# Handshake between the gather, vector and matrix engines in the general edge path, with a cleanup of unused lines in the GPS layer kernel

A Trainium2 kernel in raw Bass, reviewed for correctness before it was run.

## The reference

~~~python
import numpy as np
import jax
import jax.numpy as jnp
def _softmax(x, axis=-1):
    return jax.nn.softmax(x, axis=axis)
def _gelu(x):
    return jax.nn.gelu(x, approximate=True)
def _silu(x):
    return jax.nn.silu(x)
def _sigmoid(x):
    return jax.nn.sigmoid(x)
def _layernorm(x, axis=-1, eps=1e-05):
    m = jnp.mean(x, axis=axis, keepdims=True)
    v = jnp.var(x, axis=axis, keepdims=True)
    return (x - m) / jnp.sqrt(v + eps)
def _scatter_add(tgt, idx, src, axis=0):
    return tgt.at[idx].add(src)
def _segment_sum(src, seg, n):
    return jax.ops.segment_sum(src, seg, n)
kernel_name = 'mk_gps_d1_gnn_r8_8a821f'
def setup_inputs(seed: int=0):
    np.random.seed(seed)
    _w = jnp.asarray
    def _rec_inputs():
        import jax
        import jax.numpy as jnp
        _gk = jax.random.key(seed)
        x = -0.0003713 + 1 * jax.random.normal(jax.random.fold_in(_gk, 1), (6250, 256), jnp.float32)
        src = jax.random.randint(jax.random.fold_in(_gk, 2), (100000,), 0, 6250, jnp.int32)
        dst = jax.random.randint(jax.random.fold_in(_gk, 3), (100000,), 0, 6250, jnp.int32)
        _o = jnp.argsort(dst, stable=True)
        src = src[_o]
        dst = dst[_o]
        edge_type_16 = jax.random.randint(jax.random.fold_in(_gk, 12), (100000,), 0, 16, jnp.int32)
        edge_weight1 = jax.random.uniform(jax.random.fold_in(_gk, 13), (100000, 1), jnp.float32, 0.0, 1)
        return (x, src, dst, edge_type_16, edge_weight1)
    x, src, dst, edge_type_16, edge_weight1 = _rec_inputs()
    def _L0_gnn_setup():
        import jax, jax.numpy as jnp
        import numpy as np
        N_NODES = 6250
        N_EDGES = 100000
        NUM_RELS = 16
        FEAT = 256
        OUT = 256
        key = jax.random.key(seed)
        ks = jax.random.split(key, 7)
        h = jax.random.normal(ks[0], (N_NODES, FEAT), dtype=jnp.float32)
        norm = jax.random.uniform(ks[1], (N_EDGES, 1), dtype=jnp.float32)
        weight = jax.random.normal(ks[2], (NUM_RELS, FEAT, OUT), dtype=jnp.float32) * 0.05
        gate_weight = jax.random.normal(ks[3], (NUM_RELS, FEAT, 1), dtype=jnp.float32) * 0.05
        src = jax.random.randint(ks[4], (N_EDGES,), 0, N_NODES)
        dst = jax.random.randint(ks[5], (N_EDGES,), 0, N_NODES)
        rel_type = jax.random.randint(ks[6], (N_EDGES,), 0, NUM_RELS)
        return {'h': h, 'norm': norm, 'weight': weight, 'gate_weight': gate_weight, 'src': src, 'dst': dst, 'rel_type': rel_type}
    _L0_gnn_all = _L0_gnn_setup()
    _L0_gnn_in = {k: v for k, v in _L0_gnn_all.items() if k in ('weight', 'gate_weight')}
    del _L0_gnn_all
    def _L0_mix_setup():
        import jax, jax.numpy as jnp
        import numpy as np
        HEADS = 8
        DIM_HEAD = 64
        EPS = 1e-05
        def _inst_norm(t):
            mu = jnp.mean(t, axis=-1, keepdims=True)
            var = jnp.var(t, axis=-1, keepdims=True)
            return (t - mu) / jnp.sqrt(var + EPS)
        key = jax.random.key(seed)
        k1, k2, k3, k4 = jax.random.split(key, 4)
        b, n, dim = (4, 1024, 256)
        inner = HEADS * DIM_HEAD
        x = jax.random.normal(k1, (b, n, dim), dtype=jnp.float32)
        w_qkv = jax.random.normal(k2, (dim, 3 * inner), dtype=jnp.float32) * (1.0 / DIM_HEAD)
        w_out = jax.random.normal(k3, (inner, dim), dtype=jnp.float32) * dim ** (-0.5)
        b_out = jax.random.normal(k4, (dim,), dtype=jnp.float32) * 0.01
        return {'x': x, 'w_qkv': w_qkv, 'w_out': w_out, 'b_out': b_out}
    _L0_mix_all = _L0_mix_setup()
    _L0_mix_in = {k: v for k, v in _L0_mix_all.items() if k in ('w_qkv', 'w_out', 'b_out')}
    del _L0_mix_all
    def _L0_ffn_setup():
        import jax, jax.numpy as jnp
        import numpy as np
        NUM_EXPERTS = 8
        TOP_K = 2
        B, S, D = (8, 1024, 256)
        def _moe(tokens, router_w, w1, b1, w2, b2):
            N = tokens.shape[0]
            E = router_w.shape[0]
            logits = tokens.astype(jnp.float32) @ router_w.astype(jnp.float32).T
            probs = jax.nn.softmax(logits, axis=-1)
            rw, re = jax.lax.top_k(probs, TOP_K)
            if TOP_K > 1:
                rw = rw / jnp.maximum(rw.sum(-1, keepdims=True), 1e-12)
            rw = rw.astype(tokens.dtype)
            combine = jnp.zeros((N, E), tokens.dtype).at[jnp.arange(N)[:, None], re].set(rw)
            out = tokens
            for e in range(E):
                h = jax.nn.gelu(tokens @ w1[e] + b1[e], approximate=False)
                y = h @ w2[e] + b2[e]
                out = out + combine[:, e:e + 1] * y
            return out
        key = jax.random.key(seed)
        ks = jax.random.split(key, 4)
        scale = 1.0 / np.sqrt(D).astype(np.float32)
        return {'input_embeddings': jax.random.normal(ks[0], (B, S, D), jnp.float32), 'router_w': jax.random.normal(ks[1], (NUM_EXPERTS, D), jnp.float32) * scale, 'w1': jax.random.normal(ks[2], (NUM_EXPERTS, D, D), jnp.float32) * scale, 'b1': jnp.zeros((NUM_EXPERTS, D), jnp.float32), 'w2': jax.random.normal(ks[3], (NUM_EXPERTS, D, D), jnp.float32) * scale, 'b2': jnp.zeros((NUM_EXPERTS, D), jnp.float32)}
    _L0_ffn_all = _L0_ffn_setup()
    _L0_ffn_in = {k: v for k, v in _L0_ffn_all.items() if k in ('router_w', 'w1', 'b1', 'w2', 'b2')}
    del _L0_ffn_all
    return {'x': x, 'src': src, 'dst': dst, 'edge_type_16': edge_type_16, 'edge_weight1': edge_weight1, 'L0_gnn_weight': _L0_gnn_in['weight'], 'L0_gnn_gate_weight': _L0_gnn_in['gate_weight'], 'L0_mix_w_qkv': _L0_mix_in['w_qkv'], 'L0_mix_w_out': _L0_mix_in['w_out'], 'L0_mix_b_out': _L0_mix_in['b_out'], 'L0_ffn_router_w': _L0_ffn_in['router_w'], 'L0_ffn_w1': _L0_ffn_in['w1'], 'L0_ffn_b1': _L0_ffn_in['b1'], 'L0_ffn_w2': _L0_ffn_in['w2'], 'L0_ffn_b2': _L0_ffn_in['b2']}
def reference(x, src, dst, edge_type_16, edge_weight1, L0_gnn_weight, L0_gnn_gate_weight, L0_mix_w_qkv, L0_mix_w_out, L0_mix_b_out, L0_ffn_router_w, L0_ffn_w1, L0_ffn_b1, L0_ffn_w2, L0_ffn_b2):
    import jax
    import jax.numpy as jnp
    def _L0_gnn_ref(h, norm, weight, gate_weight, src, dst, rel_type):
        import jax, jax.numpy as jnp
        import numpy as np
        N_NODES = 6250
        N_EDGES = 100000
        NUM_RELS = 16
        FEAT = 256
        OUT = 256
        n_nodes = h.shape[0]
        all_msg = jnp.einsum('nf,rfo->rno', h, weight)
        msg = all_msg[rel_type, src] * norm
        all_gate = jnp.einsum('nf,rf->rn', h, gate_weight[..., 0])
        gate = jax.nn.sigmoid(all_gate[rel_type, src])[:, None]
        msg = msg * gate
        agg = jax.ops.segment_sum(msg, dst, num_segments=n_nodes)
        return jax.nn.relu(agg)
    def _L0_mix_ref(x, w_qkv, w_out, b_out):
        import jax, jax.numpy as jnp
        import numpy as np
        HEADS = 8
        DIM_HEAD = 64
        EPS = 1e-05
        def _inst_norm(t):
            mu = jnp.mean(t, axis=-1, keepdims=True)
            var = jnp.var(t, axis=-1, keepdims=True)
            return (t - mu) / jnp.sqrt(var + EPS)
        b, n, dim = x.shape
        qkv = x @ w_qkv
        q, k, v = jnp.split(qkv, 3, axis=-1)
        to_heads = lambda t: t.reshape(b, n, HEADS, DIM_HEAD).transpose(0, 2, 1, 3)
        q, k, v = (to_heads(q), to_heads(k), to_heads(v))
        k = _inst_norm(k)
        v = _inst_norm(v)
        dots = jnp.einsum('bhnd,bhne->bhde', k, v)
        out = jnp.einsum('bhnd,bhde->bhne', q, dots) * (1.0 / n)
        out = out.transpose(0, 2, 1, 3).reshape(b, n, HEADS * DIM_HEAD)
        return out @ w_out + b_out
    def _L0_ffn_ref(input_embeddings, router_w, w1, b1, w2, b2):
        import jax, jax.numpy as jnp
        import numpy as np
        NUM_EXPERTS = 8
        TOP_K = 2
        B, S, D = (8, 1024, 256)
        def _moe(tokens, router_w, w1, b1, w2, b2):
            N = tokens.shape[0]
            E = router_w.shape[0]
            logits = tokens.astype(jnp.float32) @ router_w.astype(jnp.float32).T
            probs = jax.nn.softmax(logits, axis=-1)
            rw, re = jax.lax.top_k(probs, TOP_K)
            if TOP_K > 1:
                rw = rw / jnp.maximum(rw.sum(-1, keepdims=True), 1e-12)
            rw = rw.astype(tokens.dtype)
            combine = jnp.zeros((N, E), tokens.dtype).at[jnp.arange(N)[:, None], re].set(rw)
            out = tokens
            for e in range(E):
                h = jax.nn.gelu(tokens @ w1[e] + b1[e], approximate=False)
                y = h @ w2[e] + b2[e]
                out = out + combine[:, e:e + 1] * y
            return out
        b, s, d = input_embeddings.shape
        tokens = input_embeddings.reshape(b * s, d)
        return _moe(tokens, router_w, w1, b1, w2, b2).reshape(b, s, d)
    xn = _layernorm(x, axis=-1)
    x = x + _L0_gnn_ref(xn, edge_weight1, L0_gnn_weight, L0_gnn_gate_weight, src, dst, edge_type_16) + _L0_mix_ref(xn[None], L0_mix_w_qkv, L0_mix_w_out, L0_mix_b_out)[0]
    x = x + _L0_ffn_ref(_layernorm(x, axis=-1)[None], L0_ffn_router_w, L0_ffn_w1, L0_ffn_b1, L0_ffn_w2, L0_ffn_b2)[0]
    return x
_drawn_inputs = setup_inputs
def setup_inputs(seed=0):
    import zlib
    import numpy as np
    out = dict(_drawn_inputs(seed))
    spreads = {'L0_ffn_b1': (0.0, 0.355), 'L0_ffn_b2': (0.0, 0.1)}
    factors = {'L0_mix_b_out': 3.867}
    for name, (base, spread) in spreads.items():
        noise = np.random.default_rng([zlib.crc32(name.encode()), seed]).standard_normal(out[name].shape)
        drawn = base * np.exp(spread * noise) if base else spread * noise
        out[name] = jnp.asarray(drawn.astype(out[name].dtype))
    for name, factor in factors.items():
        out[name] = (out[name] * factor).astype(out[name].dtype)
    return out
~~~

## The kernel before

This version passed the check below.

Parts that the change does not touch are left out, as marked.

~~~python
from contextlib import ExitStack
import concourse.bass as bass
from concourse import mybir
F32 = mybir.dt.float32
I32 = mybir.dt.int32
U32 = mybir.dt.uint32
ALU = mybir.AluOpType
ACT = mybir.ActivationFunctionType
AX = mybir.AxisListType
P = 128
EPS = 1e-5
BANK = 512
CHUNKS = 4
BATCH = CHUNKS * P
WINDOW = P
GROUP = 4
LAG = 3
BASES = 4
class Streams:
    def __init__(self, nc, ctx):
        self.nc, self.ctx = nc, ctx
        self.queue = {e: [] for e in ("sync", "scalar", "vector", "gpsimd", "tensor")}
        self.sems, self.value, self.seen = {}, {}, {}
    def sem(self, name):
        if name not in self.sems:
            self.sems[name] = self.ctx.enter_context(self.nc.semaphore("s_" + name))
            self.value[name] = 0
        return self.sems[name]
    def put(self, engine, step, make, after=(), by=1):
        waits = []
        for name, value in after:
            if self.seen.get((engine, name), 0) < value:
                self.seen[engine, name] = value
# ... lines 34 to 45 left out
        return step, self.value[step]
    def dma(self, step, out, in_, after=(), engine="sync"):
        return self.put(engine, step, lambda e: e.dma_start(out, in_), after, by=16)
def gps_layer(nc, x, src, dst, rel, norm, w_rel, w_gate, w_qkv, w_out, b_out, w_router, w1, b1, w2, b2, out):
    N, D = x.shape
    E = src.shape[0]
    R = w_rel.shape[0]
    X = w1.shape[0]
    INNER = w_out.shape[0]
    HEAD = 64
    KH = D // P
    PAIRS = INNER // P
    VK = 2 * INNER
    TILES = -(-N // P)
    LAST = N - (TILES - 1) * P
    GROUPS = -(-TILES // GROUP)
    BATCHES = -(-E // BATCH)
    TAIL = E - (BATCHES - 1) * BATCH
    BLOCK = (BATCHES - 97, 97)
    FIRST = (0, BLOCK[0])
    assert D == 2 * P and D % P == 0 and BLOCK[0] <= P and E % BATCH and R * D % BANK == 0
    NB = R * D // BANK
    PER = BANK // D
    AGG = TILES * P + WINDOW
    ctx = ExitStack()
    with ctx:
        S = Streams(nc, ctx)
        def sb(name, shape, dt=F32):
            return ctx.enter_context(nc.sbuf_tensor(name, shape, dt))
        bank = [ctx.enter_context(nc.psum_tensor(f"bank{i}", [P, BANK], F32)) for i in range(8)]
        table = nc.dram_tensor("messages", [N, R * D], F32, kind="Internal").ap()
        xnT_dram = nc.dram_tensor("xnT_scratch", [GROUPS, P, KH, GROUP * P], F32, kind="Internal").ap()
# ... lines 78 to 86 left out
        b1T = small[:, 64:64 + KH * X]
        idxT = sb("idxT", [P, CHUNKS, BATCHES], I32)
        dstT = sb("dstT", [P, CHUNKS, BATCHES])
        offT = sb("offT", [P, CHUNKS, BATCHES])
        nrmT = sb("nrmT", [P, CHUNKS, BATCHES])
        rows = sb("rows", [1, 6, BATCHES])
        basei = sb("basei", [1, BATCHES], I32)
        carrier = sb("carrier", [P, 1], I32)
        slowi = sb("slowi", [1, 1], I32)
# ... lines 96 to 100 left out
        ARENA = 23 * 1024 + 256
        arena = sb("arena", [P, ARENA])
        top = [0]
        def carve(*shape):
# ... lines 105 to 109 left out
            assert top[0] <= ARENA
            names = " ".join("abcd"[:len(shape)])
            return v.rearrange(f"p ({names}) -> p {names}", **dict(zip("abcd", shape))) if len(shape) > 1 else v
        w_s = carve(KH, R * D)
        wkv_s = carve(KH, VK)
# ... lines 115 to 136 left out
        LENT = 2 * PAIRS * D
        wqT, wout_s = (agg[:, KH - 1, AGG - LENT + i * PAIRS * D:AGG - LENT + (i + 1) * PAIRS * D].rearrange(
            "p (j o) -> p j o", j=PAIRS) for i in range(2))
        SLOTS = 6
        top[0] = 0
        msg = carve(SLOTS, CHUNKS, D)
        onehot = carve(2, CHUNKS, WINDOW)
        x_g = carve(2, GROUP, D)
        xnT_g = carve(2, KH, GROUP * P)
# ... lines 146 to 160 left out
        combT = carve(GROUP * P)
        dstG, nrmG, idxG = carve(CHUNKS), carve(CHUNKS), sb("idxG", [P, CHUNKS], I32)
        V = lambda step, make, after=(): S.put("vector", step, make, after)
        A = lambda step, make, after=(): S.put("scalar", step, make, after)
        T = lambda step, make, after=(): S.put("tensor", step, make, after)
        G = lambda step, make, after=(): S.put("gpsimd", step, make, after)
# ... lines 167 to 171 left out
        def load_x(t):
            after = [xn_made[t - 4]] if t >= 4 else []
            if tile_rows(t) < P:
                z = V("x_pad", lambda e: e.memset(x_ring[:, t % 4, :], 0.0), after)
                after = after + [z]
            n = tile_rows(t)
            x_loaded[t] = S.dma(f"x_load{t % 4}", x_ring[0:n, t % 4, :], x[t * P:t * P + n, :], after)
        xn_made = {}
        for t in range(3):
# ... lines 181 to 188 left out
        for a, t in zip((src, dst, rel, norm.rearrange("e a -> (e a)")), (src_i, dst_i, rel_i, nrm_f)):
            n0, n1 = BLOCK[0] * BATCH, (BATCHES - 1) * BATCH
            for o, i in ((t[0:BLOCK[0], 0, :], a[0:n0].rearrange("(b e) -> b e", e=BATCH)),
                         (t[0:BLOCK[1] - 1, 1, :], a[n0:n1].rearrange("(b e) -> b e", e=BATCH)),
# ... lines 193 to 258 left out
        def copy_turned(t):
            after = [turned[t]] + ([table_read[t - 3], xnT_stored[t - 3]] if t >= 3 else [])
            xnT_made[t] = A("xnT", lambda e: e.copy(xnT_ring[:, t % 3, :, :],
                                                    bank[6][:, 0:D].rearrange("p (h n) -> p h n", h=KH)), after)
            g, k = divmod(t, GROUP)
            xnT_stored[t] = S.dma(f"xnT_store{t % 3}", xnT_dram[g, :, :, k * P:(k + 1) * P],
# ... lines 265 to 272 left out
        def sigmoid(t):
            after = [gates_done[t]] + (evacuated[(t - 1) * NB - 2:(t - 1) * NB] if t >= 2 else [])
            gate_made[t] = A("gate", lambda e: e.activation(gate_ring[:, t % 2, :], bank[7][:, 0:R], ACT.Sigmoid), after)
        kv_done, dots_done, table_bank = {}, {}, {}
        def keys_values(t):
# ... lines 278 to 285 left out
        def head_squares(t):
            after = [kv_done[t]] + ([roots[t - 1]] if t else [centered])
            for c in range(2):
                squared[t] = A("squares", lambda e, c=c: e.activation(
                    sq[:, c * INNER:(c + 1) * INNER], bank[3 + c][:, :], ACT.Square), after)
            v_made[t] = A("values", lambda e: e.copy(v_s, bank[4][:, :]), [dots_done[t - 1]] if t else [])
        def head_vars(t):
# ... lines 293 to 295 left out
            H = INNER // HEAD
            roots[t] = V("head_vars", lambda e: e.tensor_tensor(hs[:, 2, 0:H], hs[:, 1, 0:H], hs[:, 1, H:2 * H], ALU.mult), [s])
        def head_scale(t):
            H = INNER // HEAD
# ... lines 300 to 306 left out
        def dots(t):
            def make(e):
                for j in range(PAIRS):
                    m = e.matmul(bank[5][:, j * P:(j + 1) * P], v_s[:, j * P:(j + 1) * P], k_s[:, j * P:(j + 1) * P],
                                 start=t == 0 and j == 0, stop=t == TILES - 1, skip_group_check=True)
                return m
            dots_done[t] = T("dots", make, [v_made[t], k_made[t]])
# ... lines 314 to 322 left out
        def evacuate(t, n):
            i = t * NB + n
            after = [table_bank[i], gate_made[t]] + ([stored[t - 2]] if t >= 2 else [edge_lists_done])
            for r in range(PER):
                o = stage[:, t % 2, n * PER + r, :]
                s = bank[i % 3][:, r * D:(r + 1) * D]
                g = gate_ring[:, t % 2, n * PER + r:n * PER + r + 1]
                if n % 2:
                    done = A("stage_act", lambda e, o=o, s=s, g=g: e.activation(o, s, ACT.Copy, scale=g), after)
                else:
                    done = V("stage_dve", lambda e, o=o, s=s, g=g: e.tensor_scalar(o, s, g, None, ALU.mult), after)
            evacuated.append(done)
        def store(t):
# ... lines 336 to 363 left out
        for f, (name, o, s) in enumerate((("idx", idxT, idx_f), ("dst", dstT, dst_f), ("off", offT, off_f), ("nrm", nrmT, nrm_f))):
            for k, n in enumerate(BLOCK):
                b = 3 + (2 * f + k) % 2
                def make(e, s=s, k=k, n=n, b=b):
                    for j in range(CHUNKS):
                        m = e.transpose(bank[b][:, j * P:j * P + n], s[0:n, k, j * P:(j + 1) * P], ident[0:n, 0:n])
                    return m
                m = T("turn_edges", make, [off, consts] + ([turned_bank[b]] if b in turned_bank else []))
                turned_bank[b] = copied = V("edge_copy", lambda e, o=o, k=k, n=n, b=b: e.tensor_copy(
                    o[:, :, FIRST[k]:FIRST[k] + n],
                    bank[b][:, :].rearrange("p (j b) -> p j b", j=CHUNKS)[:, :, 0:n]), [m])
        def ext_rows(e):
            for i in range(2):
                for k, n in enumerate(BLOCK):
                    m = e.matmul(bank[3][0:1, i * 256 + FIRST[k]:i * 256 + FIRST[k] + n], ext[0:n, k, i:i + 1],
                                 ident[0:n, 0:n], start=True, stop=True)
            return m
        m = T("ext_rows", ext_rows, [copied])
        r = V("ext_copy", lambda e: e.tensor_copy(rows[0:1, 0:2, :], bank[3][0:1, :].rearrange(
            "p (i b) -> p i b", i=2)[:, :, 0:BATCHES]), [m])
        r0 = V("ext_copy", lambda e: e.tensor_copy(basei[:, :], bank[3][0:1, 0:BATCHES]), [m])
        def turn_wq(e):
            for j in range(PAIRS):
# ... lines 387 to 394 left out
        evacuated_start = wqT_made
        order, closed, emitted = [], [0] * BATCHES, 0
        def batches_to(n, groups):
            nonlocal emitted
            while emitted < min(n, BATCHES):
                closed[emitted] = groups * GROUP * P
                order.append(("batch", emitted))
                emitted += 1
        def enough(g):
            return BATCHES if (g + 1) * GROUP * P >= N else -(-(g + 1) * GROUP * P * E // N // BATCH) + LAG
        batches_to(enough(0), 0)
        order += [("open", 0), ("norm", 0), ("route", 0), ("choose", 0), ("up", 0, 0)]
        for g in range(GROUPS):
            for x_ in range(X):
                if g + 1 < GROUPS:
                    if x_ == X - 4:
                        batches_to(enough(g + 1), g + 1)
                        order.append(("open", g + 1))
                    if x_ == X - 3:
                        order.append(("norm", g + 1))
                    if x_ == X - 2:
                        order.append(("route", g + 1))
                    if x_ == X - 1:
                        order.append(("choose", g + 1))
                nxt = (g, x_ + 1) if x_ + 1 < X else (g + 1, 0)
                started = g + 1 + (x_ >= X - 4 and g + 1 < GROUPS)
                if nxt[0] < GROUPS:
                    order.append(("up", *nxt))
                batches_to(emitted + 1, started)
                order.append(("down", g, x_))
                batches_to(emitted + 1, started)
            order.append(("close", g))
        assert emitted == BATCHES
        b = 0
        while b < BATCHES:
            n = b
            while n < BATCHES and closed[n] == closed[b]:
                n += 1
            r1 = V("bounds", lambda e, b=b, n=n: e.memset(rows[0:1, 2, b:n], float(closed[b])))
            b = n
        q = V("even", lambda e: e.tensor_tensor(rows[0:1, 3, :], rows[0:1, 0, :], rows[0:1, 2, :], ALU.is_ge), [r, r1])
        q1 = V("even", lambda e: e.tensor_tensor(rows[0:1, 4, :], rows[0:1, 1, :], rows[0:1, 0, :], ALU.subtract), [r])
        q1 = V("even", lambda e: e.tensor_scalar(rows[0:1, 4, :], rows[0:1, 4, :], float(WINDOW), None, ALU.is_lt), [q1])
        q = V("even", lambda e: e.tensor_tensor(rows[0:1, 5, :], rows[0:1, 3, :], rows[0:1, 4, :], ALU.mult), [q1])
        q = V("even", lambda e: e.tensor_reduce(flag[:, 0:1], rows[0:1, 5, :], AX.X, ALU.min), [q])
        q = V("even", lambda e: e.tensor_scalar(flag[:, 1:2], flag[:, 0:1], -1.0, 1.0, ALU.mult, ALU.add), [q])
        slow_known = V("even", lambda e: e.tensor_copy(slowi[:, :], flag[:, 1:2]), [q])
        m = T("slow_all", lambda e: e.matmul(bank[4][:, 0:1], ones1[:, :], flag[:, 1:2], start=True, stop=True), [slow_known])
        q = V("mask", lambda e: e.tensor_scalar(slow_all[:, :], bank[4][:, 0:1], -float(2 * AGG), None, ALU.mult), [m])
        offsets = V("mask", lambda e: e.tensor_scalar(offT[:, :, :], offT[:, :, :], slow_all[:, 0:1], None, ALU.add), [q])
        kv_read[-1] = [offsets]
        after_setup = True
        for t in range(TILES):
            if t + 3 < TILES:
                load_x(t + 3)
            if t == 0:
                S.put("tensor", "pe_setup", lambda e: e.transpose(bank[5][:, 0:P], ident[:, :], ident[:, :]),
                      [offsets, evacuated_start])
            keys_values(t)
            head_squares(t)
            if t + 2 < TILES:
                ln_stats(t + 2)
                ln_sqrt(t + 2)
            head_vars(t)
            if t + 1 < TILES:
                turn(t + 1)
            messages(t, 0)
            evacuate(t, 0)
            messages(t, 1)
            evacuate(t, 1)
            if t + 1 < TILES:
                copy_turned(t + 1)
            head_scale(t)
            for n in range(2, 5):
                messages(t, n)
                evacuate(t, n)
            if t + 1 < TILES:
                gates(t + 1)
            if t + 2 < TILES:
                normalize(t + 2)
            for n in range(5, NB):
                messages(t, n)
                evacuate(t, n)
            if t + 1 < TILES:
                sigmoid(t + 1)
            dots(t)
            store(t)
        z = V("fold_zero", lambda e: e.memset(bd, 0.0), [stored[TILES - 1], stored[TILES - 2]])
        for q in range(2):
            half = slice(q * HEAD, (q + 1) * HEAD)
            s = V("fold_dots", lambda e, half=half: e.tensor_scalar(
                bd[half, :, half], bank[5][half, :].rearrange("p (j d) -> p j d", j=PAIRS)[:, :, half],
                1.0 / N, None, ALU.mult), [z, dots_done[TILES - 1]])
        def fold_out(e):
            for j in range(PAIRS):
                m = e.matmul(bank[3 + j // 2][:, (j % 2) * D:(j % 2 + 1) * D], bd[:, j, :], wout_s[:, j, :],
                             start=True, stop=True)
            return m
        m = T("fold_out", fold_out, [s, wout_in] + kv_read[TILES - 1])
        for b in range(2):
            s = V("fold_copy", lambda e, b=b: e.tensor_copy(
                fold[:, 2 * b:2 * b + 2, :], bank[3 + b][:, :].rearrange("p (j o) -> p j o", j=2)), [m])
        def fold_in(e):
            for h in range(KH):
                for j in range(PAIRS):
                    m = e.matmul(bank[0][:, h * D:(h + 1) * D], wqT[:, j, h * P:(h + 1) * P], fold[:, j, :],
                                 start=j == 0, stop=j == PAIRS - 1)
            return m
        m = T("fold_in", fold_in, [s] + evacuated[-3:])
        mix_made = V("mix", lambda e: e.tensor_copy(mix[:, :, :], bank[0][:, :].rearrange("p (h o) -> p h o", h=KH)), [m])
        agg_zero.append(V("lent_zero", lambda e: e.memset(agg[:, KH - 1, AGG - LENT:AGG], 0.0), [m]))
        agg_zero = [agg_zero[-2], agg_zero[-1]]
        table_in = [stored[TILES - 1], stored[TILES - 2]]
        phase_a = table_in + [mix_made]
        table_rows = table.rearrange("n (r o) -> (n r) o", r=R)
        edge_rows = (P, CHUNKS)
        g_free, g_idx, g_msg, g_oh, g_ps, g_add = (S.sem(f"general_{n}") for n in ("free", "idx", "msg", "onehot", "psum", "add"))
        from_pe, from_dve = bank[0], bank[0]
        def general_pool(e):
            slow = e.value_load(slowi[0:1, 0:1], min_val=0, max_val=1)
            with e.If(slow):
                with e.Fori(0, BATCHES) as b:
                    e.wait_ge(g_free, b)
                    e.tensor_copy(idxG[:, :], idxT[:, :, bass.ds(b, 1)].rearrange("p j o -> p (j o)")).then_inc(g_idx, 1)
                    e.wait_ge(g_idx, b + 1)
                    e.tensor_tensor(carrier[:, :], carrier[:, :], carrier[:, :], ALU.add)
                    for j in range(CHUNKS):
                        e.indirect_dma_start(msg[:, 0, j, :], None, table_rows,
                                             bass.IndirectOffsetOnAxis(idxG[:, j:j + 1], 0)).then_inc(g_msg, 16)
                    e.wait_ge(g_msg, b * 16 * CHUNKS + 16 * CHUNKS)
                e.wait_ge(g_free, BATCHES)
        def general_vector(e):
            slow = e.value_load(slowi[0:1, 0:1], min_val=0, max_val=1)
            with e.If(slow):
                with e.Fori(0, BATCHES) as b:
                    e.tensor_copy(dstG.unsqueeze(2), dstT[:, :, bass.ds(b, 1)])
                    e.tensor_copy(nrmG.unsqueeze(2), nrmT[:, :, bass.ds(b, 1)]).then_inc(g_add, 1)
                    with e.Fori(0, TILES) as w:
                        e.wait_ge(g_add, b * (2 * TILES + 1) + 1)
                        for j in range(CHUNKS):
                            o = e.tensor_scalar(onehot[:, 0, j, :], iota[:, :], dstG[:, j:j + 1], nrmG[:, j:j + 1],
                                                ALU.is_equal, ALU.mult)
                        o.then_inc(g_oh, 1)
                        e.tensor_scalar(dstG, dstG, float(P), None, ALU.subtract).then_inc(g_add, 1)
                        e.wait_ge(g_add, b * (2 * TILES + 1) + w * 2 + 2)
                        e.wait_ge(g_ps, b * TILES + w + 1)
                        cols = agg[:, :, bass.ds(w * P, P)]
                        e.tensor_tensor(cols, cols, from_pe[:, 0:D].rearrange("p (h n) -> p h n", h=KH),
                                        ALU.add).then_inc(g_add, 1)
                        e.wait_ge(g_add, b * (2 * TILES + 1) + w * 2 + 3)
                    e.sem_inc(g_free, 1)
        def general_tensor(e):
            slow = e.value_load(slowi[0:1, 0:1], min_val=0, max_val=1)
            with e.If(slow):
                with e.Fori(0, BATCHES) as b:
                    with e.Fori(0, TILES) as w:
                        e.wait_ge(g_msg, b * 16 * CHUNKS + 16 * CHUNKS)
                        e.wait_ge(g_oh, b * TILES + w + 1)
                        for h in range(KH):
                            for j in range(CHUNKS):
                                m = e.matmul(from_dve[:, h * P:(h + 1) * P], msg[:, 0, j, h * P:(h + 1) * P],
                                             onehot[:, 0, j, :], start=j == 0, stop=j == CHUNKS - 1)
                        m.then_inc(g_ps, 1)
        S.put("gpsimd", None, general_pool, table_in + [slow_known, copied])
        S.put("vector", None, general_vector, phase_a + agg_zero + [slow_known])
        S.put("tensor", None, general_tensor, phase_a + [slow_known])
        gathered, hot, summed, added, base = {}, {}, {}, {}, {}
        def gather(b):
            after = ([summed[b - SLOTS]] if b >= SLOTS else table_in + [offsets])
            def make(e):
                for j in range(CHUNKS):
                    m = e.indirect_dma_start(msg[:, b % SLOTS, j, :], None, table_rows,
                                             bass.IndirectOffsetOnAxis(idxT[:, j, b:b + 1], 0))
                    if j < CHUNKS - 1:
                        m.then_inc(S.sem(f"gather{b % SLOTS}"), 16)
                return m
            S.put("gpsimd", f"gather{b % SLOTS}", make, after, by=16)
            S.value[f"gather{b % SLOTS}"] += 16 * (CHUNKS - 1)
            gathered[b] = (f"gather{b % SLOTS}", S.value[f"gather{b % SLOTS}"])
        def one_hot(b):
            def make(e):
                for j in range(CHUNKS):
                    m = e.tensor_scalar(onehot[:, b % 2, j, :], iota[:, :], offT[:, j, b:b + 1], nrmT[:, j, b:b + 1],
                                        ALU.is_equal, ALU.mult)
                return m
            hot[b] = V("onehot", make, ([summed[b - 2]] if b >= 2 else phase_a + [offsets]))
        def sum_batch(b):
            ps = bank[b % 2]
            def make(e):
                for h in range(KH):
                    for j in range(CHUNKS):
                        m = e.matmul(ps[:, h * P:(h + 1) * P], msg[:, b % SLOTS, j, h * P:(h + 1) * P],
                                     onehot[:, b % 2, j, :], start=j == 0, stop=j == CHUNKS - 1)
                return m
            summed[b] = T("sum_batch", make, [gathered[b], hot[b]] + ([added[b - 2]] if b >= 2 else phase_a))
        def add_batch(b):
            def make(e):
                if b % BASES == 0:
                    n = min(BASES, BATCHES - b)
                    _, values = nc.values_load_multi_w_load_instructions(
                        basei[0:1, b:b + n], engines=[e.engine], min_val=0, max_val=AGG - WINDOW,
                        skip_runtime_bounds_check_because="a destination is a node")
                    base.update({b + i: v for i, v in enumerate(values)})
                cols = agg[:, :, bass.ds(base[b], WINDOW)]
                return e.tensor_tensor(cols, cols, bank[b % 2][:, 0:D].rearrange("p (h n) -> p h n", h=KH), ALU.add)
            added[b] = V("add_batch", make, [summed[b], slow_known] + ([added[b - 1]] if b else []))
        def batch(b):
            if b == 0:
                for i in range(min(SLOTS, BATCHES)):
                    gather(i)
                one_hot(0)
            if b + 1 < BATCHES:
                one_hot(b + 1)
            sum_batch(b)
            if b + SLOTS < BATCHES:
                gather(b + SLOTS)
            add_batch(b)
            added_last[0] = added[b]
        added_last = [None]
        tiles_of = lambda g: min(GROUP, TILES - g * GROUP)
        group_in, xnT_in, x2_made, x2_read, acc_made = {}, {}, {}, {}, {}
        relu_read, x3_made, x3T_made, comb_made, store_out = {}, {}, {}, {}, {}
        opened, up_done, h_made, down_done, y_read, misc_read = {}, {}, {}, {}, [], []
        x3_turned, b2_read, up_last = {}, {}, {}
        def load_group(g):
            K = tiles_of(g)
            after = [opened[g - 2]] if g >= 2 else phase_a
            full = K if (g * GROUP + K) * P <= N else K - 1
            n0 = g * GROUP * P
            if full:
                group_in[g] = S.dma(f"group_x{g % 2}", x_g[:, g % 2, 0:full, :],
                                    x[n0:n0 + full * P, :].rearrange("(k p) o -> p k o", p=P), after)
            if full < K:
                group_in[g] = S.dma(f"group_x{g % 2}", x_g[0:LAST, g % 2, full, :], x[n0 + full * P:N, :], after)
            group_xnT = [xnT_stored[t] for t in range(g * GROUP, g * GROUP + K)]
            xnT_in[g] = S.dma(f"group_xnT{g % 2}", xnT_g[:, g % 2, :, 0:K * P], xnT_dram[g, :, :, 0:K * P], after + group_xnT)
        def open_group(g):
            s = g % 2
            if g + 1 < GROUPS:
                pass
            for k in range(tiles_of(g)):
                t = g * GROUP + k
                for h in range(KH):
                    r = V("relu", lambda e, t=t, h=h: e.tensor_scalar(
                        relu[:, t % 2, h, :], agg[:, h, t * P:(t + 1) * P], 0.0, boutT[:, h:h + 1], ALU.max, ALU.add),
                        [added_last[0]] + ([relu_read[t - 2]] if t >= 2 else []))
                def make(e, t=t, k=k, s=s):
                    for h in range(KH):
                        e.matmul(bank[2][:, 0:D], xnT_g[:, s, h, k * P:(k + 1) * P], mix[:, h, :],
                                 start=h == 0, stop=False, skip_group_check=True)
                    for h in range(KH):
                        m = e.matmul(bank[2][:, h * P:(h + 1) * P], relu[:, t % 2, h, :], ident[:, :],
                                     start=False, stop=h == KH - 1, skip_group_check=True)
                    return m
                relu_read[t] = T("x2_sum", make, [r, xnT_in[g]] + ([x2_read[t - 1]] if t else []) + ([b2_read[g - 1]] if g else []))
                x2_read[t] = V("x2", lambda e, k=k, s=s: e.tensor_tensor(
                    acc[:, s, k, :], bank[2][:, 0:D], x_g[:, s, k, :], ALU.add),
                    [relu_read[t], group_in[g]] + ([store_out[g - 2]] if g >= 2 else []))
                q = V("x2_stats", lambda e, k=k, s=s: e.bn_stats(stB[:, k, 0:6], acc[:, s, k, :]), [x2_read[t]])
                q = V("x2_stats", lambda e, k=k: e.bn_aggr(mvB[:, k, :], stB[:, k, 0:6]), [q])
            opened[g] = x2_read[t]
            if g + 2 < GROUPS:
                load_group(g + 2)
            x2_made[g] = V("x2_stats", lambda e: e.tensor_scalar(
                sdB[:, 0, 0:tiles_of(g)].unsqueeze(2), mvB[:, 0:tiles_of(g), 1:2], EPS, None, ALU.add), [q])
        def norm_group(g):
            s, K = g % 2, tiles_of(g)
            q = A("x2_sqrt", lambda e: e.activation(sdB[:, 1, 0:K], sdB[:, 0, 0:K], ACT.Sqrt), [x2_made[g]])
            q = V("x2_rstd", lambda e: e.reciprocal(sdB[:, 2, 0:K], sdB[:, 1, 0:K]), [q])
            for k in range(K):
                x3_made[g, k] = V("x3", lambda e, k=k: e.tensor_scalar(
                    x3[:, k, :], acc[:, s, k, :], mvB[:, k, 0:1], sdB[:, 2, k:k + 1], ALU.subtract, ALU.mult),
                    [q] + ([x3_turned[g - 1]] if g else []))
            acc_made[g] = V("acc", lambda e: e.tensor_tensor(acc[:, s, 0:K, :], acc[:, s, 0:K, :], x3[:, 0:K, :], ALU.add),
                            [x3_made[g, K - 1]])
            for k in range(K):
                def make(e, k=k):
                    for h in range(KH):
                        m = e.transpose(bank[3][:, h * P:(h + 1) * P], x3[:, k, h * P:(h + 1) * P], ident[:, :])
                    return m
                x3_turned[g] = T("turn_x3", make, [x3_made[g, k]] + misc_read[-1:])
                x3T_made[g] = A("x3T", lambda e, k=k: e.copy(
# ... lines 677 to 698 left out
        def choose_group(g):
            s, K = g % 2, tiles_of(g)
            q = comb_made[g]
            for k in range(K):
                q1 = V("top2", lambda e, k=k: e.max(topB[:, k, :], lgB[:, 2, k, :]), [q])
            for k in range(K):
                q2 = V("top2", lambda e, k=k: e.max_index(topi[:, k, :], topB[:, k, :], lgB[:, 2, k, :]), [q1])
            q = V("top2", lambda e: e.tensor_tensor(smB[:, 3, 0:K].unsqueeze(2), topB[:, 0:K, 0:1], topB[:, 0:K, 1:2], ALU.add), [q1])
            q = V("top2", lambda e: e.tensor_scalar(smB[:, 4, 0:K], smB[:, 3, 0:K], 1e-12, None, ALU.max), [q])
            q = V("top2", lambda e: e.reciprocal(smB[:, 5, 0:K], smB[:, 4, 0:K]), [q])
            V("top2", lambda e: e.tensor_copy(wB[:, 1, 0:K, :], topi[:, 0:K, 0:2]), [q2])
            q = V("top2", lambda e: e.tensor_tensor(wB[:, 0, 0:K, :], topB[:, 0:K, 0:2],
                                                    smB[:, 5, 0:K].unsqueeze(2).to_broadcast([P, K, 2]), ALU.mult), [q])
            for k in range(K):
                for i, o in ((0, combB[:, s, k, :]), (1, c2B[:, 0, k, :])):
                    q1 = V("top2", lambda e, k=k, i=i, o=o: e.tensor_scalar(
                        o, iota[:, 0:X], wB[:, 1, k, i:i + 1], wB[:, 0, k, i:i + 1], ALU.is_equal, ALU.mult),
                        [q] + ([down_done[g - 2, X - 1]] if g >= 2 else []))
            comb_made[g] = V("top2", lambda e: e.tensor_tensor(combB[:, s, 0:K, :], combB[:, s, 0:K, :], c2B[:, 0, 0:K, :], ALU.add), [q1])
            def make(e):
                for k in range(K):
                    m = e.matmul(bank[2][0:X, k * P:(k + 1) * P], combB[:, s, k, :], ident[:, :], start=True, stop=True)
                return m
            m = T("turn_comb", make, [comb_made[g], opened[g]])
            q = A("combT", lambda e: e.copy(combT[0:X, 0:K * P], bank[2][0:X, 0:K * P]), [m] + ([b2_read[g - 1]] if g else []))
            for k in range(K):
                m = T("b2_sum", lambda e, k=k: e.matmul(bank[2][:, 0:D], combT[0:X, k * P:(k + 1) * P], b2_s[:, :],
                                                        start=True, stop=True), [q, experts_in] + ([b2r] if k else []))
                b2r = V("b2_add", lambda e, k=k: e.tensor_tensor(acc[:, s, k, :], bank[2][:, 0:D], acc[:, s, k, :], ALU.add),
                        [m, acc_made[g]])
            b2_read[g] = acc_made[g] = b2r
        ups = [0]
        def up(g, x_):
            s, n = g % 2, tiles_of(g) * P
            for f in range(KH):
                i = ups[0]
                ups[0] += 1
                def make(e, f=f, i=i):
                    for h in range(KH):
                        m = e.matmul(bank[4 + i % 2][:, 0:n], w1_s[:, h, x_, f * P:(f + 1) * P], x3T[:, s, h, 0:n],
                                     start=h == 0, stop=h == KH - 1)
                    return m
                m = T("up", make, [x3T_made[g], experts_in] + ([h_made[i - 2]] if i >= 2 else []))
                up_last[g] = m
                after = [m] + ([down_order[-1]] if down_order else [])
                if len(down_order) >= 1:
                    after = [m, down_order[-1]]
                h_made[i] = A("h", lambda e, f=f, i=i: e.activation(
                    h_s[:, (i // 2) % 2, f, 0:n], bank[4 + i % 2][:, 0:n], ACT.Gelu,
                    bias=b1T[:, x_ * KH + f:x_ * KH + f + 1]), after)
            h_of[g, x_] = (h_made[i], (i // 2) % 2)
        h_of, down_order = {}, []
        def down(g, x_):
            s = g % 2
            made, hslot = h_of[g, x_]
            for k in range(tiles_of(g)):
                i = len(y_read)
                def make(e, k=k, i=i):
                    for f in range(KH):
                        m = e.matmul(bank[6 + i % 2][:, 0:D], h_s[:, hslot, f, k * P:(k + 1) * P], w2_s[:, f, x_, :],
                                     start=f == 0, stop=f == KH - 1)
                    return m
                m = T("down", make, [made] + ([y_read[i - 2]] if i >= 2 else []))
                y_read.append(V("y_add", lambda e, k=k, i=i: e.scalar_tensor_tensor(
                    acc[:, s, k, :], bank[6 + i % 2][:, 0:D], combB[:, s, k, x_:x_ + 1], acc[:, s, k, :], ALU.mult, ALU.add),
                    [m, comb_made[g], y_read[-tiles_of(g)] if x_ else acc_made[g]]))
            down_order.append(m)
            down_done[g, x_] = y_read[-1]
        def close_group(g):
            s, K = g % 2, tiles_of(g)
            full = K if (g * GROUP + K) * P <= N else K - 1
            n0 = g * GROUP * P
            if full:
                store_out[g] = S.dma(f"out_store{s}", out[n0:n0 + full * P, :].rearrange("(k p) o -> p k o", p=P),
                                     acc[:, s, 0:full, :], [y_read[-1]])
            if full < K:
                store_out[g] = S.dma(f"out_store{s}", out[n0 + full * P:N, :], acc[0:LAST, s, full, :], [y_read[-1]])
        load_group(0)
        load_group(1)
        steps = {"batch": batch, "open": open_group, "norm": norm_group, "route": route_group,
                 "choose": choose_group, "up": up, "down": down, "close": close_group}
        for name, *args in order:
            steps[name](*args)
        finals = {s: v for s, v in S.value.items() if s.startswith(("out_store", "table_store", "xnT_store"))}
        block = ctx.enter_context(nc.Block())
        @block.sync
        def _(eng):
            for emit in S.queue["sync"]:
                emit(eng)
# ... lines 788 to 805 left out
_INS = ["x", "src", "dst", "edge_type_16", "edge_weight1", "L0_gnn_weight", "L0_gnn_gate_weight", "L0_mix_w_qkv",
        "L0_mix_w_out", "L0_mix_b_out", "L0_ffn_router_w", "L0_ffn_w1", "L0_ffn_b1", "L0_ffn_w2", "L0_ffn_b2"]
def kernel(**inputs):
# ... lines 809 to 813 left out
    for name in _INS:
        a = np.ascontiguousarray(inputs[name])
        arrays[f"in_{name}"] = a
        args.append(nc.dram_tensor(f"in_{name}", a.shape, mybir.dt.from_np(a.dtype), kind="ExternalInput").ap())
    shape = arrays["in_x"].shape
    args.append(nc.dram_tensor("out_dram", shape, F32, kind="ExternalOutput").ap())
# ... lines 820 to 823 left out
~~~

## The change

The general edge path runs only when the sorted edge batches do not fit the windowed fast path. The change makes its Pool gather loop start only after the Vector engine has entered that path, by giving `g_free` one opening credit and moving Pool's waits up by one. Unused names, an empty branch and a repeated assignment are removed, so the rest of the kernel is meant to behave as before.

~~~diff
--- before.py
+++ after.py
@@ -442,9 +442,8 @@
         m = T("slow_all", lambda e: e.matmul(bank[4][:, 0:1], ones1[:, :], flag[:, 1:2], start=True, stop=True), [slow_known])
         q = V("mask", lambda e: e.tensor_scalar(slow_all[:, :], bank[4][:, 0:1], -float(2 * AGG), None, ALU.mult), [m])
         offsets = V("mask", lambda e: e.tensor_scalar(offT[:, :, :], offT[:, :, :], slow_all[:, 0:1], None, ALU.add), [q])
         kv_read[-1] = [offsets]
-        after_setup = True
         for t in range(TILES):
             if t + 3 < TILES:
                 load_x(t + 3)
             if t == 0:
@@ -506,27 +505,27 @@
         agg_zero = [agg_zero[-2], agg_zero[-1]]
         table_in = [stored[TILES - 1], stored[TILES - 2]]
         phase_a = table_in + [mix_made]
         table_rows = table.rearrange("n (r o) -> (n r) o", r=R)
-        edge_rows = (P, CHUNKS)
         g_free, g_idx, g_msg, g_oh, g_ps, g_add = (S.sem(f"general_{n}") for n in ("free", "idx", "msg", "onehot", "psum", "add"))
         from_pe, from_dve = bank[0], bank[0]
         def general_pool(e):
             slow = e.value_load(slowi[0:1, 0:1], min_val=0, max_val=1)
             with e.If(slow):
                 with e.Fori(0, BATCHES) as b:
-                    e.wait_ge(g_free, b)
+                    e.wait_ge(g_free, b + 1)
                     e.tensor_copy(idxG[:, :], idxT[:, :, bass.ds(b, 1)].rearrange("p j o -> p (j o)")).then_inc(g_idx, 1)
                     e.wait_ge(g_idx, b + 1)
                     e.tensor_tensor(carrier[:, :], carrier[:, :], carrier[:, :], ALU.add)
                     for j in range(CHUNKS):
                         e.indirect_dma_start(msg[:, 0, j, :], None, table_rows,
                                              bass.IndirectOffsetOnAxis(idxG[:, j:j + 1], 0)).then_inc(g_msg, 16)
                     e.wait_ge(g_msg, b * 16 * CHUNKS + 16 * CHUNKS)
-                e.wait_ge(g_free, BATCHES)
+                e.wait_ge(g_free, BATCHES + 1)
         def general_vector(e):
             slow = e.value_load(slowi[0:1, 0:1], min_val=0, max_val=1)
             with e.If(slow):
+                e.sem_inc(g_free, 1)
                 with e.Fori(0, BATCHES) as b:
                     e.tensor_copy(dstG.unsqueeze(2), dstT[:, :, bass.ds(b, 1)])
                     e.tensor_copy(nrmG.unsqueeze(2), nrmT[:, :, bass.ds(b, 1)]).then_inc(g_add, 1)
                     with e.Fori(0, TILES) as w:
@@ -629,10 +628,8 @@
             group_xnT = [xnT_stored[t] for t in range(g * GROUP, g * GROUP + K)]
             xnT_in[g] = S.dma(f"group_xnT{g % 2}", xnT_g[:, g % 2, :, 0:K * P], xnT_dram[g, :, :, 0:K * P], after + group_xnT)
         def open_group(g):
             s = g % 2
-            if g + 1 < GROUPS:
-                pass
             for k in range(tiles_of(g)):
                 t = g * GROUP + k
                 for h in range(KH):
                     r = V("relu", lambda e, t=t, h=h: e.tensor_scalar(
@@ -740,10 +737,8 @@
                     return m
                 m = T("up", make, [x3T_made[g], experts_in] + ([h_made[i - 2]] if i >= 2 else []))
                 up_last[g] = m
                 after = [m] + ([down_order[-1]] if down_order else [])
-                if len(down_order) >= 1:
-                    after = [m, down_order[-1]]
                 h_made[i] = A("h", lambda e, f=f, i=i: e.activation(
                     h_s[:, (i // 2) % 2, f, 0:n], bank[4 + i % 2][:, 0:n], ACT.Gelu,
                     bias=b1T[:, x_ * KH + f:x_ * KH + f + 1]), after)
             h_of[g, x_] = (h_made[i], (i // 2) % 2)
~~~

## The check

The check is the build for the chip, then a run in the instruction-level simulator with its race detector on. The run must end, and the outputs must be finite and agree with the reference within bounds. The ways it can end:

A. it passes
B. a data race: two accesses to the same memory (SBUF, PSUM or DRAM) that nothing orders, a PSUM bank conflict among them
C. a semaphore race: a wait that different increments can meet, or an increment or clear that is not ordered with a wait and can change what the wait sees
D. deadlock or hang: instructions wait on each other for ever, whether the build finds the cycle, the simulator stops, or the run times out
E. NaN or inf turns up in an output or on the way
F. wrong values: finite, but they differ from the reference by more than the check allows
G. a read of memory that was never written or still holds another tile's data, or an access out of bounds
H. the build refuses the kernel: no space, an operand or instruction that the hardware rules do not allow, or a check of the builder such as low-precision accumulation
I. the chip stops the program with an error

## The review, before the run

**Counts on `g_free`.** Vector now issues one `e.sem_inc(g_free, 1)` on entering `e.If(slow)`, then one at the end of each of its BATCHES trips.
- With E = 100000 and BATCH = 512, BATCHES is 196, so the final value is 197.
- Pool trip b waits for `b + 1`. Trip 0 needs 1, the opening credit. Trip 1 needs 2, the credit plus batch 0. Trip 195 needs 196, the credit plus batches 0 to 194.
- The closing wait, `e.wait_ge(g_free, BATCHES + 1)`, needs 197, which is reached exactly.
- Every increment comes from Vector in program order, so no other engine's increment can meet a wait early. No clear of `g_free` appears in the code shown.

**Branch agreement.** The opening increment and both waits sit inside `with e.If(slow)`. Pool, Vector and Tensor each load the same `slowi[0:1, 0:1]` after `slow_known`. Either all three enter or none does, so a skipped path leaves no unmatched wait.

**Deadlock.** Pool now depends on Vector reaching `general_vector`, which waits for `phase_a + agg_zero + [slow_known]`. The visible producers are the table stores, the mix fold, the zeroing of `agg` and the copy into `slowi`. All are queued before `general_pool`, and the gathers come after it. No cycle appears: Pool waits for Vector's credit, Tensor waits for Pool's `g_msg` and Vector's `g_oh`, and Vector waits for Tensor's `g_ps`.

**Is the increment a safe signal?** A bare `sem_inc` does not signal that earlier Vector work has completed. The opening credit need not carry that meaning, because Pool still waits for its own inputs through `table_in + [slow_known, copied]`. The increment at the end of a batch follows `e.wait_ge(g_add, ... + 3)`, so the last `agg` add has landed.

**Reuse of `msg[:, 0]` and `idxG`.** `msg` takes 6·4·256 = 6144 floats at the arena base, within the 8192 floats of `w_s`. `table_in` covers the last message matmuls that read `w_s`. Inside the path, Pool's next trip waits until Vector has seen `g_ps` for all 49 windows, so Tensor has finished reading `msg`. `idxG` is rewritten only after `g_msg` reaches the full 64 per batch. The fast gathers follow the closing wait.

**Does the check reach this path?**
- A batch of 512 sorted edges spans about 512/16 = 32 nodes, well under WINDOW = 128.
- `enough(0)` is 16 + 3 = 19 batches, so batch 19 starts near node 608 against a bound of 512.
- Batch 35 starts near 1120 against 1024, and batch 51 near 1632 against 1536.
- The margin is about 96 nodes. The random drift of a sorted position is at most about 10 nodes (one sigma).

So `slow` should be 0, and all three engines skip the edited block at run time.

**Removed lines.**
- The second `after = [m, down_order[-1]]` equals `[m] + ([down_order[-1]] if down_order else [])` whenever the list is non-empty, so the waits on `h` are identical.
- `if g + 1 < GROUPS: pass` did nothing.
- `after_setup` and `edge_rows` have no use in the visible code. A use in an omitted line would raise a NameError at build, which is the only build risk here.

**Build rules.** `sem_inc` on Vector was already used in this function, and `wait_ge` with `b + 1` is already used for `g_idx`. There are no new operands, tiles or shapes.

**Numerics, banks and uninitialised reads.** No arithmetic, PSUM bank, access pattern or tile changes. `dstG` and `nrmG` are still written at the top of each Vector batch before they are read.

**Least trusted place.** The opening `e.sem_inc(g_free, 1)` with the shifted waits deserves the least trust, because an off-by-one there could hang the general path or let Pool rewrite `msg` too early. The counts close at 197, and the given inputs should not enter the path.

Chances: A 94%, B 1%, C 1%, D 1.5%, E 0.3%, F 0.7%, G 0.3%, H 1%, I 0.2%.

Forecast: A.

## The result

The version passed the check.

## Which parts matter

Each of these was run through the same check:

- the change without its part at lines 517 to 517 (from `e.wait_ge(g_free, b)`) of the kernel before: passed the check
- the change without its part at lines 525 to 525 (from `e.wait_ge(g_free, BATCHES)`) of the kernel before: passed the check
- the change without its part at lines 529 to 529 (from `with e.Fori(0, BATCHES) as b:`) of the kernel before: passed the check

## Why

**The edited block is off the executed path, and the part-out runs show it.** All three engine functions put their handshake under `with e.If(slow)`, each loading the same `slowi[0:1, 0:1]`. Each part of the handshake was left out alone, and each time the check passed. Had the path been entered, each of these should have failed:

- Without `e.sem_inc(g_free, 1)` on entry, Pool's first trip stops at `e.wait_ge(g_free, b + 1)`, which needs 1. In `general_vector`, Vector's only remaining increment is `e.sem_inc(g_free, 1)` after its window loop, and every window of that loop waits on `g_ps`. Tensor gives `g_ps` only after `g_msg`, and Pool gives `g_msg` only after its own wait. That is a closed cycle, so the run would hang.
- With Pool's loop wait left at `b`, trip 1 needs 1, which the entry credit already supplies. Pool could rewrite `msg[:, 0, j, :]` for batch 1 while Tensor still reads batch 0.
- With the closing wait left at `BATCHES` (196), the credit and 195 finished batches satisfy it. Pool could go on to `gather(0)`, whose slot 0 is the same `msg` storage, while the last batch is still being summed.

The first case decides most plainly: a hang does not depend on timing. So on these inputs `slow` was 0.

**Why the flag is 0.** Each batch must span less than `WINDOW` and start no earlier than the node bound in `closed`. A batch of 512 edges spans about 512 / 16 = 32 nodes. `enough(0)` is 16 + 3 = 19, so batch 19 starts near node 608 against a bound of 512. The same 96-node margin returns at batches 35 and 51. Random drift is about 10 nodes at one sigma. The lead comes from `LAG = 3`, which is three batches of 32 nodes.

**The counts themselves agree.** Vector gives one credit and then one increment per batch, 197 in all. Pool's trip b needs b + 1, which is the credit plus the b earlier batches. The closing wait, `BATCHES + 1`, needs 197. Before the change the same relation held without the credit, with waits of b and 196. The change therefore shifts both sides by one, and a slip on either side alone gives one of the failures above.

**Order inside the general path.** Vector's end-of-batch increment follows waits on `g_ps` for each window and on the last `g_add`. Tensor has then finished reading `msg`, and the last `agg` add has completed. This is by reading; not run.

**The removed lines change nothing.** The second `after = [m, down_order[-1]]` repeated the value just computed for a non-empty `down_order`. The `pass` branch was empty. The build succeeded, so no line evaluated on this build needed `after_setup` or `edge_rows`.

**What is not settled.** No run shown enters the general path, so the new handshake rests on counting alone. An input in which some batch spans `WINDOW` nodes or more, or starts below its node bound in `closed`, would be needed to exercise it; not run.

## On a chip

The simulator pass leaves the new handshake untested on a chip as well, since the part-out runs show that the path was not entered on these inputs. If another input entered it, the bare `e.sem_inc(g_free, 1)` would be a sequencer instruction; the Trainium skill's page "PSUM — Partial Sum Buffer" says such an increment does not itself signal that earlier engine work has finished. By the code, the end-of-batch increment relies on the `g_ps` and `g_add` waits before it, and the opening one needs no such meaning; neither was run on a chip.

## The review in hindsight

The forecast was right, and two steps carried it. The first was the count of credits against waits, ending at 197 on both sides. The second was the question "Does the check reach this path?", answered with the 32-node span and the 96-node margin and concluding that "`slow` should be 0".

The part-out runs confirm that second step: removing the opening credit alone would hang the path if it were entered, yet it passed. They also mean that the first step, though sound by reading, was not what this check tested. The review noted that the given inputs should not enter the path, but did not add that a pass would then say nothing about the handshake.

Its remark that a bare `sem_inc` does not signal completed work, followed by the `g_add` wait that covers it, closed the right doubt.

## What to carry to other kernels

When a change sits under a runtime branch, work out from the inputs whether the check takes that branch before judging the edit by its result. Here three incomplete versions of one handshake all passed, because the branch was not taken. For a credit added to a semaphore as a start signal, check that every wait that counts its later increments has moved with it, the closing wait included, and recount the first trip, the second trip and the final total.
